# A change to a kernel

A Trainium2 kernel in Tile. Each change is traced through the code before it is run; then its result is given, and at the end why.

## The inputs

The reference program's inputs, by name, type and shape:

~~~text
x: float32 [64, 256, 320]
ctx_2048: float32 [64, 77, 512]
fside_S_0: float32 [256]
L0_xattn_Wq: float32 [320, 320]
L0_xattn_Wk: float32 [320, 512]
L0_xattn_Wv: float32 [320, 512]
L0_xattn_Wk_ip: float32 [320, 512]
L0_xattn_Wv_ip: float32 [320, 512]
L0_xattn_Wo: float32 [320, 320]
L0_xattn_bo: float32 [320]
L1_xattn_W_q: float32 [320, 320]
L1_xattn_W_k: float32 [512, 320]
L1_xattn_W_v: float32 [512, 320]
L1_xattn_W_k_ip: float32 [512, 320]
L1_xattn_W_v_ip: float32 [512, 320]
L1_xattn_W_out: float32 [320, 320]
L1_xattn_b_out: float32 [320]
~~~

## The kernel

This version passes the check below.

~~~python
from contextlib import ExitStack
import concourse.bass as bass
import concourse.tile as tile
from concourse import mybir
from concourse.masks import make_identity
from concourse._compat import with_exitstack
F32 = mybir.dt.float32
AF = mybir.ActivationFunctionType
ALU = mybir.AluOpType
AX = mybir.AxisListType
PSUM = bass.MemoryType.PSUM
H = 20
D = 16
C = 320
E = 512
S = 256
T = 77
NIP = 4
TT = T - NIP
P = 128
KE = E // P
PAD = 32
CP = H * PAD
HALF = 64
CH = (0, 128, 192)
CK = C + HALF
GV = T + D + 1
UNITS = ((0, 0), (0, 1), (1, 0), (1, 1), (2, 0))
NU = 2 * len(UNITS)
LAG = NU + 3
SCALE = D**-0.5
SEM = 0.5
EPS = 1e-12
@with_exitstack
def tile_two_cross_attentions(ctx: ExitStack, tc: tile.TileContext, a: dict, out: bass.AP):
    nc = tc.nc
    x_in, c_in, cip_in = a["x"], a["ctx"], a["ctx_ip"]
    NB = x_in.shape[1] // S
    NP = NB // 2
    S2 = 2 * S
    const = ctx.enter_context(tc.tile_pool(name="const", bufs=1))
    big = ctx.enter_context(tc.tile_pool(name="big", bufs=2))
    sp = ctx.enter_context(tc.tile_pool(name="sp", bufs=2))
    small = ctx.enter_context(tc.tile_pool(name="small", bufs=4))
    psc = ctx.enter_context(tc.tile_pool(name="psc", bufs=2, space=PSUM))
    dram = ctx.enter_context(tc.tile_pool(name="dram", bufs=1, space=bass.MemoryType.DRAM))
    ptr = ctx.enter_context(tc.tile_pool(name="ptr", bufs=2, space=PSUM))
    pms = ctx.enter_context(tc.tile_pool(name="pms", bufs=2, space=PSUM))
    def load_chan(name):
        w = const.tile([P, 3, C], F32, tag=name, name=name)
        nc.vector.memset(w[:HALF, 2, :], 0.0)
        nc.sync.dma_start(w[:, :2, :], a[name][: 2 * P, :].rearrange("(i p) c -> p i c", p=P))
        nc.sync.dma_start(w[HALF:, 2, :], a[name][2 * P :, :])
        return w
    def load_out(name):
        w = const.tile([P, 3, C], F32, tag=name, name=name)
        nc.vector.memset(w[:HALF, 2, :], 0.0)
        for h in range(H):
            r = h % 8 * D + HALF * (h >= 16)
            nc.sync.dma_start(w[r : r + D, h // 8, :], a[name][h * PAD : h * PAD + D, :])
        return w
    def load_ctx_weight(name, into=None):
        w = const.tile([P, KE, C], F32, tag=name, name=name) if into is None else into
        nc.sync.dma_start(w, a[name].rearrange("(k p) c -> p k c", p=P))
        return w
    def load_key_weight(name, into=None):
        w = const.tile([P, KE, CK], F32, tag=name, name=name) if into is None else into
        rows = a[name].rearrange("(k p) c -> p k c", p=P)
        nc.sync.dma_start(w[:, :, :C], rows)
        nc.sync.dma_start(w[:, :, C:], rows[:, :, C - HALF :])
        return w
    def load_bias(name):
        w = const.tile([P, 3], F32, tag=name, name=name)
        for i, c0 in enumerate(CH):
            nc.sync.dma_start(w[:, i : i + 1], a[name][c0 : c0 + P, :])
        return w
    cts, xts = {}, {}
    def load_context(p):
        ct = cts[p] = big.tile([P, KE, 2, T], F32, tag="ct", name=f"ct{p}", bufs=3)
        nc.sync.dma_start(
            ct.rearrange("p k b t -> p k (b t)"),
            c_in[:, 2 * p * T : 2 * (p + 1) * T].rearrange("(k p) t -> p k t", p=P),
        )
    def load_x(p):
        xt = xts[p] = big.tile([P, 3, S2], F32, tag="x", name=f"x{p}", bufs=3)
        for i, c0 in enumerate(CH):
            nc.sync.dma_start(xt[:, i, :], x_in[c0 : c0 + P, p * S2 : (p + 1) * S2])
    wk, wv, wq, wo, bo = [None] * 2, [None] * 2, [None] * 2, [None] * 2, [None] * 2
    wk[0] = load_key_weight("wk0")
    load_context(0)
    load_x(0)
    wq[0], wv[0] = load_chan("wq0"), load_ctx_weight("wv0")
    wkip = big.tile([P, KE, CK], F32, tag="x", name="wkip", bufs=3)
    wvip = big.tile([P, KE, C], F32, tag="x", name="wvip", bufs=3)
    cip = big.tile([P, KE, NIP * NB], F32, tag="q1", name="cip")
    wk[1], wv[1] = load_key_weight("wk1"), load_ctx_weight("wv1")
    load_ctx_weight("wvip1", wvip)
    load_key_weight("wkip1", wkip)
    nc.sync.dma_start(cip, cip_in.rearrange("(k p) t -> p k t", p=P))
    wo[0], bo[0] = load_out("wo0"), load_bias("bo0")
    wq[1] = load_chan("wq1")
    wo[1], bo[1] = load_out("wo1"), load_bias("bo1")
    smask = const.tile([P, 2], F32, tag="smask", name="smask")
    nc.sync.dma_start(smask, a["smask"])
    ident = const.tile([P, P], F32, tag="ident", name="ident")
    make_identity(nc, ident)
    ones = const.tile([P, P], F32, tag="ones", name="ones")
    nc.vector.memset(ones, 1.0)
    def blocks(name, rows, n, width):
        m = const.tile([P, n], F32, tag=name, name=name)
        nc.gpsimd.memset(m, 1.0)
        nc.gpsimd.affine_select(
            out=m[:rows], in_=m[:rows], pattern=[[-width, n]], compare_op=ALU.is_ge,
            fill=0.0, base=0, channel_multiplier=1,
        )
        nc.gpsimd.affine_select(
            out=m[:rows], in_=m[:rows], pattern=[[width, n]], compare_op=ALU.is_ge,
            fill=0.0, base=width - 1, channel_multiplier=-1,
        )
        return m
    head_mask = blocks("head_mask", P, 8, D)
    nc.gpsimd.tensor_add(head_mask[:, :4], head_mask[:, :4], head_mask[:, 4:])
    ip_mask = blocks("ip_mask", H * NIP, H, NIP)
    vpad = [const.tile([T, H // 2, 3, D], F32, tag=f"v{b}", name=f"v{b}") for b in range(2)]
    gv = [const.tile([TT, H, GV], F32, tag=f"gv{b}", name=f"gv{b}") for b in range(2)]
    for b in range(2):
        nc.vector.memset(vpad[b], 0.0)
        nc.vector.memset(gv[b][:, :, GV - 1 :], 1.0)
    vip_rows = dram.tile([NIP * NB, C], F32, tag="vip_rows", name="vip_rows")
    kipT = const.tile([P, 3, NIP * NB], F32, tag="kipT", name="kipT")
    rip = const.tile([P, NIP * NB], F32, tag="rip", name="rip")
    def image_tokens():
        for i in range(3):
            ps = pms.tile([P, 512], F32, tag="ms", name=f"kip_ps{i}")
            for k in range(KE):
                nc.tensor.matmul(
                    ps[:, : NIP * NB], wkip[:, k, i * P : (i + 1) * P], cip[:, k, :],
                    start=(k == 0), stop=(k == KE - 1),
                )
            nc.scalar.copy(kipT[:, i, :], ps[:, : NIP * NB])
        for r0 in range(0, NIP * NB, P):
            n = min(P, NIP * NB - r0)
            ps = pms.tile([P, 512], F32, tag="ms", name=f"vip_ps{r0}")
            for k in range(KE):
                nc.tensor.matmul(
                    ps[:n, :C], cip[:, k, r0 : r0 + n], wvip[:, k, :], start=(k == 0), stop=(k == KE - 1)
                )
            rows = small.tile([P, C], F32, tag="num", name=f"vip_rows{r0}", bufs=2)
            nc.scalar.copy(rows[:n], ps[:n, :C])
            nc.sync.dma_start(vip_rows[r0 : r0 + n, :], rows[:n])
        sq = wkip.rearrange("p k c -> p (k c)")[:, : KE * NIP * NB].rearrange("p (k t) -> p k t", k=KE)
        nc.vector.tensor_mul(sq, cip, cip)
        ps = pms.tile([P, 512], F32, tag="ms", name="ss_ps")
        for k in range(KE):
            nc.tensor.matmul(ps[:, : NIP * NB], ones, sq[:, k, :], start=(k == 0), stop=(k == KE - 1))
        nc.vector.tensor_scalar_max(rip, ps[:, : NIP * NB], EPS * EPS)
        nc.scalar.activation(rip, rip, AF.Sqrt)
        nc.vector.reciprocal(rip, rip)
    kTs, kbds, qs, vips, aTs = {}, {}, {}, {}, {}
    def keys(l, p, i):
        nt = (T, TT)[l]
        if i == 0:
            kTs[l] = big.tile([P, 3, 2, T], F32, tag=f"kT{l}", name=f"kT{l}_{p}", bufs=1)
        kT = kTs[l]
        ps = pms.tile([P, 512], F32, tag="ms", name=f"k_ps{l}_{p}_{i}")
        pv = ps[:, : 2 * nt].rearrange("p (b t) -> p b t", b=2)
        for k in range(KE):
            nc.tensor.matmul(
                pv, wk[l][:, k, i * P : (i + 1) * P], cts[p][:, k, :, :nt], start=(k == 0), stop=(k == KE - 1)
            )
        nc.scalar.copy(kT[:, i, :, :nt], pv)
        if i < 2:
            return
        if l:
            nc.gpsimd.tensor_copy(
                kT[:, :, :, nt:],
                kipT[:, :, 2 * p * NIP : 2 * (p + 1) * NIP].rearrange("p i (b t) -> p i b t", b=2),
            )
    def keys_by_head(l, p, b):
        kbd = kbds[l, b] = big.tile([P, 3, 4, T], F32, tag=f"kbd{l}", name=f"kbd{l}_{p}_{b}")
        full = [P, 3, 4, T]
        nc.gpsimd.tensor_tensor(
            kbd,
            kTs[l][:, :, b, :].unsqueeze(2).broadcast_to(full),
            head_mask[:, :4].unsqueeze(1).unsqueeze(3).broadcast_to(full),
            ALU.mult,
        )
    def values(l, p, b):
        nt = (T, TT)[l]
        ps = pms.tile([P, 512], F32, tag="ms", name=f"v_ps{l}_{p}_{b}")
        for k in range(KE):
            nc.tensor.matmul(
                ps[:nt, :C], cts[p][:, k, b, :nt], wv[l][:, k, :], start=(k == 0), stop=(k == KE - 1)
            )
        if l:
            nc.scalar.copy(
                gv[b][:, :, T : T + D], ps[:nt, :C].rearrange("p (h d) -> p h d", d=D)
            )
            return
        v = ps[:nt, :C].rearrange("p (j e d) -> p j e d", e=2, d=D)
        for e in range(2):
            nc.scalar.copy(vpad[b][:nt, :, 2 * e, :], v[:, :, e, :])
    def image_values(p, b):
        n, r0 = H * NIP, (2 * p + b) * NIP
        vip = vips[p, b] = big.tile([n, C], F32, tag="vip", name=f"vip{p}_{b}", bufs=3)
        for h in range(H):
            nc.sync.dma_start(vip[h * NIP : (h + 1) * NIP, :], vip_rows[r0 : r0 + NIP, :])
        v = vip.rearrange("p (h d) -> p h d", d=D)
        nc.gpsimd.tensor_tensor(v, v, ip_mask[:n].unsqueeze(2).broadcast_to([n, H, D]), ALU.mult)
    def gram(p, b):
        ct = cts[p]
        ps = pms.tile([P, 512], F32, tag="ms", name=f"g_ps{p}_{b}")
        for k in range(KE):
            nc.tensor.matmul(ps[:TT, :T], ct[:, k, b, :TT], ct[:, k, b, :], start=(k == 0), stop=(k == KE - 1))
        g = small.tile([TT, T], F32, tag="gram", name=f"gram{p}_{b}", bufs=2)
        nc.vector.tensor_copy(g[:, :TT], ps[:TT, :TT])
        t0 = (2 * p + b) * NIP
        nc.vector.tensor_mul(g[:, TT:], ps[:TT, TT:T], rip[:TT, t0 : t0 + NIP])
        nc.gpsimd.tensor_copy(gv[b][:, :, :T], g.unsqueeze(1).broadcast_to([TT, H, T]))
    def queries(l, p, m):
        xt = xts[p]
        ps = pms.tile([P, 512], F32, tag="ms", name=f"q_ps{l}_{p}_{m}")
        if m < 2:
            if m == 0:
                qs[l, p] = (
                    big.tile([P, 2, S2], F32, tag=f"q{l}", name=f"q{l}_{p}"),
                    big.tile([P, 2, P], F32, tag=f"qs{l}", name=f"qs{l}_{p}"),
                )
            for i in range(3):
                nc.tensor.matmul(
                    ps, wq[l][:, i, m * P : (m + 1) * P], xt[:, i, :], start=(i == 0), stop=(i == 2)
                )
            nc.scalar.copy(qs[l, p][0][:, m, :], ps)
            return
        for i in range(3):
            for s in range(2):
                nc.tensor.matmul(
                    ps[s * HALF : (s + 1) * HALF, :S].rearrange("p (b t) -> p b t", b=2),
                    wq[l][:, i, C - HALF :],
                    xt[:, i, :].rearrange("p (b s t) -> p b s t", b=2, s=2)[:, :, s, :],
                    start=(i == 0), stop=(i == 2),
                )
        nc.scalar.copy(qs[l, p][1].rearrange("p b t -> p (b t)"), ps[:, :S])
    def project(l, p, m):
        aT, xt = aTs[l, p], xts[p]
        ps = pms.tile([P, 512], F32, tag="ms", name=f"o_ps{l}_{p}_{m}")
        for k in range(3):
            nc.tensor.matmul(ps, wo[l][:, k, CH[m] : CH[m] + P], aT[:, k, :], start=(k == 0), stop=(k == 2))
        nc.vector.scalar_tensor_tensor(
            xt[:, m, :], ps, bo[l][:, m : m + 1], xt[:, m, :], ALU.add, ALU.add
        )
        if l:
            r0, c0 = (HALF, 2 * P) if m == 2 else (0, CH[m])
            nc.sync.dma_start(out[c0 : c0 + P - r0, p * S2 : (p + 1) * S2], xt[r0:, m, :])
    def eight(t, b, u):
        part, s = UNITS[u]
        if part == 2:
            return t[:, b, :, 16:]
        return t[:, b, s, 8 * part : 8 * part + 8].rearrange("p (j g) ... -> p j g ...", j=2)
    stats = {}
    ws, pts = {}, {}
    def scores(l, p, b, u):
        nt = (T, TT)[l]
        name = f"{l}_{p}_{b}{u}"
        part, s = UNITS[u]
        q, kbd = qs[l, p], kbds[l, b]
        if l and (b, u) == (0, 0):
            stats[p] = (
                small.tile([P, 2, 2, H, NIP], F32, tag="att", name=f"att{p}", bufs=2),
                big.tile([P, 2, 2, H, NIP + D + 1], F32, tag="sums", name=f"sums{p}", bufs=2),
                small.tile([P, 2, 2, H], F32, tag="nrm", name=f"nrm{p}", bufs=2),
            )
        ps = psc.tile([P, 2, 512], F32, tag="sc", name=f"sc{name}")
        for j in range(2):
            r0, t0 = j * HALF, b * S + s * P
            rows = q[1][r0 : r0 + HALF, b, :] if part == 2 else q[0][r0 : r0 + HALF, part, t0 : t0 + P]
            nc.tensor.matmul(
                ps[:, j, : 4 * T], rows, kbd[r0 : r0 + HALF, part].rearrange("p g t -> p (g t)"),
                start=True, stop=True,
            )
        sc = ps[:, :, : 4 * T].rearrange("p j (g t) -> p j g t", t=T)
        mx = small.tile([P, 2, 4], F32, tag="mx", name=f"mx{name}")
        nc.vector.tensor_reduce(mx, sc[:, :, :, :nt], AX.X, ALU.max)
        w = ws[l] = sp.tile([P, 2, 4, T], F32, tag=f"w{l}", name=f"w{name}")
        nc.vector.tensor_tensor(
            w[:, :, :, :nt], sc[:, :, :, :nt], mx.unsqueeze(3).broadcast_to([P, 2, 4, nt]), ALU.subtract
        )
        if l:
            nc.scalar.copy(eight(stats[p][0], b, u), sc[:, :, :, nt:])
    def exponential(l):
        wt = ws[l][:, :, :, : (T, TT)[l]]
        nc.scalar.activation(wt, wt, AF.Exp, scale=SCALE)
    def normalize(g):
        w = ws[0]
        sm = small.tile([P, 2, 4], F32, tag="sm", name=f"sm{g}")
        nc.vector.tensor_reduce(sm, w, AX.X, ALU.add)
        nc.vector.reciprocal(sm, sm)
        nc.gpsimd.tensor_tensor(w, w, sm.unsqueeze(3).broadcast_to([P, 2, 4, T]), ALU.mult)
    def transposed(l, p, b, u, w):
        nt = (T, TT)[l]
        part, s = UNITS[u]
        if l:
            pt = pts[l] = sp.tile([TT, 8, P], F32, tag="pt1", name=f"pt1_{p}_{b}_{u}")
        for j in range(2):
            ps = ptr.tile([P, 4, P], F32, tag="tr", name=f"tr{l}_{p}_{b}{u}_{j}")
            for i in range(4):
                nc.tensor.transpose(ps[:nt, i, :], w[:, j, i, :nt], ident)
            if l:
                to = pt[:, 4 * j : 4 * j + 4, :]
            else:
                four, at = (4, j) if part == 2 else (2 * part + j, s)
                if at == 0:
                    pts[0, four] = sp.tile([T, 4, S], F32, tag="pt0", name=f"pt0_{p}_{b}_{four}", bufs=4)
                to = pts[0, four][:, :, at * P : (at + 1) * P]
            nc.scalar.copy(to, ps[:nt])
    def semantics(p, b, u, w):
        _, sums, nrm = stats[p]
        ps = psc.tile([P, 2, 512], F32, tag="sc", name=f"sem{p}_{b}{u}")
        part, _ = UNITS[u]
        for j in range(2):
            for i in range(4):
                h = 16 + i if part == 2 else 8 * part + 4 * j + i
                nc.tensor.matmul(
                    ps[:, j, i * GV : (i + 1) * GV], pts[1][:, 4 * j + i, :], gv[b][:, h, :],
                    start=True, stop=True,
                )
        sm = ps[:, :, : 4 * GV].rearrange("p j (g t) -> p j g t", t=GV)
        nc.scalar.copy(eight(sums, b, u), sm[:, :, :, TT:])
        prod = sp.tile([P, 2, 4, TT], F32, tag="prod", name=f"prod{p}_{b}{u}", bufs=1)
        nc.vector.tensor_tensor(prod, sm[:, :, :, :TT], w[:, :, :, :TT], ALU.mult)
        nc.vector.tensor_reduce(eight(nrm, b, u), prod, AX.X, ALU.add)
    def attend(p, b, parts):
        if (0, p) not in aTs:
            aTs[0, p] = big.tile([P, 3, S2], F32, tag="aT0", name=f"aT0_{p}", bufs=1)
        ps = pms.tile([P, 512], F32, tag="ms", name=f"pv{p}_{b}_{parts[0]}")
        for n, i in enumerate(parts):
            for e in range(2):
                for j in range(4):
                    pair = CH[i] // PAD + j
                    nc.tensor.matmul(
                        ps[j * PAD : (j + 1) * PAD, n * S : (n + 1) * S],
                        vpad[b][:, pair, e : e + 2, :].rearrange("p e d -> p (e d)"),
                        pts[0, pair // 2][:, pair % 2 * 2 + e, :],
                        start=(e == 0), stop=(e == 1),
                    )
        n = len(parts)
        nc.scalar.copy(
            aTs[0, p][:, parts[0] : parts[0] + n, b * S : (b + 1) * S],
            ps[:, : n * S].rearrange("p (n t) -> p n t", n=n),
        )
    recs = {}
    def text_output(p, b):
        sums = stats[p][1]
        if b == 0:
            recs[p] = small.tile([P, 2, 2, H], F32, tag="rec", name=f"rec{p}", bufs=2)
            aTs[1, p] = big.tile([P, 3, S2], F32, tag="aT1", name=f"aT1_{p}", bufs=1)
        rec = recs[p]
        nc.vector.reciprocal(rec[:, b], sums[:, b, :, :, NIP + D])
        an = big.tile([P, 2, H, D], F32, tag="an", name=f"an{p}_{b}", bufs=1)
        for s in range(2):
            nc.gpsimd.tensor_tensor(
                an[:, s], sums[:, b, s, :, NIP : NIP + D],
                rec[:, b, s].unsqueeze(2).broadcast_to([P, H, D]), ALU.mult,
            )
        return an
    def text_transposed(p, b, an):
        for s in range(2):
            ps = ptr.tile([P, 4, P], F32, tag="tr", name=f"atr{p}_{b}{s}")
            for i in range(3):
                nc.tensor.transpose(ps[:, i, :], an[:, s].rearrange("p h d -> p (h d)")[:, CH[i] : CH[i] + P], ident)
            t0 = b * S + s * P
            nc.scalar.copy(aTs[1, p][:, :, t0 : t0 + P], ps[:, :3])
    def image_weights(p):
        att, sums, nrm = stats[p]
        flat = "p b s h -> p (b s h)"
        num = small.tile([P, 2, 2, H, NIP], F32, tag="num", name=f"num{p}", bufs=2)
        n3 = num.rearrange("p b s h t -> p (b s h) t")
        s3, a3 = (t.rearrange("p b s h t -> p (b s h) t") for t in (sums, att))
        r, rec = nrm.rearrange(flat), recs[p].rearrange(flat)
        nc.vector.tensor_mul(r, r, rec)
        nc.vector.tensor_mul(r, r, rec)
        nc.vector.tensor_scalar_max(r, r, EPS * EPS)
        nc.scalar.activation(r, r, AF.Sqrt)
        nc.vector.reciprocal(r, r)
        nc.vector.tensor_mul(r, r, rec)
        full = [P, 4 * H, NIP]
        nc.vector.tensor_mul(n3, s3[:, :, :NIP], r.unsqueeze(2).broadcast_to(full))
        nc.vector.scalar_tensor_tensor(n3, n3, SEM / SCALE, a3, ALU.mult, ALU.add)
        mx = small.tile([P, 4 * H], F32, tag="imx", name=f"imx{p}", bufs=2)
        nc.vector.tensor_reduce(mx, n3, AX.X, ALU.max)
        nc.vector.tensor_sub(n3, n3, mx.unsqueeze(2).broadcast_to(full))
        nc.scalar.activation(n3, n3, AF.Exp, scale=SCALE)
        nc.vector.tensor_reduce(mx, n3, AX.X, ALU.add)
        nc.vector.reciprocal(mx, mx)
        m4 = mx.rearrange("p (b s h) -> p b s h", b=2, s=2)
        nc.vector.tensor_mul(m4, m4, smask.unsqueeze(1).unsqueeze(3).broadcast_to([P, 2, 2, H]))
        nc.vector.tensor_mul(n3, n3, mx.unsqueeze(2).broadcast_to(full))
        return num
    def image_transposed(p, num):
        n = H * NIP
        ps = ptr.tile([P, 4, P], F32, tag="tr", name=f"itr{p}")
        for b in range(2):
            for s in range(2):
                nc.tensor.transpose(ps[:n, 2 * b + s, :], num[:, b, s].rearrange("p h t -> p (h t)"), ident)
        wT = big.tile([n, S2], F32, tag="iwT", name=f"iwT{p}", bufs=1)
        nc.scalar.copy(wT, ps[:n].rearrange("p j t -> p (j t)"))
        return wT
    def image_attend(p, wT, i):
        ps = pms.tile([P, 512], F32, tag="ms", name=f"ipv{p}_{i}")
        for b in range(2):
            nc.tensor.matmul(
                ps[:, b * S : (b + 1) * S], vips[p, b][:, CH[i] : CH[i] + P],
                wT[:, b * S : (b + 1) * S], start=True, stop=True,
            )
        aT = aTs[1, p]
        nc.vector.tensor_add(aT[:, i, :], ps, aT[:, i, :])
    made = {}
    def fillers(k, p):
        f = ([], [])
        def add(half, q, fn, *args):
            if 0 <= q < NP:
                f[half].append((fn, args))
        if k == 0:
            add(0, p - 1, gram, p - 1, 0)
            add(0, p - 1, values, 1, p - 1, 0)
            add(1, p - 1, project, 0, p - 1, 0)
        elif k == 1:
            add(0, p - 1, project, 0, p - 1, 1)
            add(1, p - 1, project, 0, p - 1, 2)
            add(1, p, keys_by_head, 0, p, 1)
        elif k == 2:
            add(0, p - 1, queries, 1, p - 1, 0)
            add(1, p - 1, queries, 1, p - 1, 1)
            add(1, p - 1, queries, 1, p - 1, 2)
        elif k == 3:
            add(0, p + 1, keys, 0, p + 1, 0)
            add(0, p, values, 0, p, 1)
            add(1, p + 1, keys, 0, p + 1, 1)
            add(1, p + 1, keys, 0, p + 1, 2)
        elif k == 4:
            add(0, p - 1, keys_by_head, 1, p - 1, 1)
            add(0, p - 1, gram, p - 1, 1)
            add(0, p - 1, values, 1, p - 1, 1)
            add(1, p - 2, lambda: made.update(wT=image_transposed(p - 2, made["num"])))
            for i in range(3):
                add(1, p - 2, lambda i=i: image_attend(p - 2, made["wT"], i))
        elif k == 5:
            add(0, p - 2, project, 1, p - 2, 0)
            add(1, p - 2, project, 1, p - 2, 1)
        elif k == 6:
            add(0, p - 2, project, 1, p - 2, 2)
            add(1, p + 1, load_x, p + 1)
            add(1, p + 1, keys_by_head, 0, p + 1, 0)
            add(1, p + 1, values, 0, p + 1, 0)
        elif k == 7:
            for i in range(3):
                add(i > 0, p, keys, 1, p, i)
            for b in range(2):
                add(1, p, image_values, p, b)
        elif k == 8:
            add(0, p + 1, queries, 0, p + 1, 0)
            add(1, p, keys_by_head, 1, p, 0)
        else:
            add(0, p + 1, queries, 0, p + 1, 1)
            add(1, p + 1, queries, 0, p + 1, 2)
        return f
    def unit(g):
        return (g // NU, g % NU // len(UNITS), g % len(UNITS)) if 0 <= g < NP * NU else None
    for i in range(3):
        keys(0, 0, i)
    keys_by_head(0, 0, 0)
    values(0, 0, 0)
    for m in range(3):
        queries(0, 0, m)
    image_tokens()
    an = []
    last0 = last1 = None
    for g in range(NP * NU + LAG + 4):
        p, k = divmod(g, NU)
        if k == 0 and p + 1 < NP:
            load_context(p + 1)
        first, second = fillers(k, p)
        now0, now1 = unit(g), unit(g - LAG)
        if now0:
            scores(0, *now0)
        if now1:
            scores(1, *now1)
        if last1:
            transposed(1, *last1)
        if now0:
            exponential(0)
        for fn, args in first:
            fn(*args)
        if last0:
            transposed(0, *last0)
        if now1:
            exponential(1)
        if now0:
            normalize(g)
        for args in an:
            text_transposed(*args)
        an = []
        if last1:
            q, b, u, w = last1
            semantics(q, b, u, w)
            if u == len(UNITS) - 1:
                an.append((q, b, text_output(q, b)))
                if b:
                    made["num"] = image_weights(q)
        if last0:
            q, b, u, _ = last0
            if u == 1:
                attend(q, b, (0,))
            elif u == len(UNITS) - 1:
                attend(q, b, (1, 2))
        for fn, args in second:
            fn(*args)
        last0 = (*now0, ws[0]) if now0 else None
        last1 = (*now1, ws[1]) if now1 else None
def kernel(**inputs):
    import numpy as np
    import concourse.bacc as bacc
    from concourse.bass_utils import run_bass_kernel_spmd
    given = {k: np.asarray(v) for k, v in inputs.items()}
    nb = given["x"].shape[0]
    ctx_rows = given["ctx_2048"].reshape(nb * T, E)
    ip_rows = given["ctx_2048"][:, TT:, :].reshape(nb * NIP, E)
    def padded(w):
        rows = np.zeros((H, PAD, C), w.dtype)
        rows[:, :D] = w.reshape(H, D, C)
        return rows.reshape(CP, C)
    laid = {
        "x": given["x"].reshape(nb * S, C).T,
        "ctx": ctx_rows.T,
        "ctx_ip": ip_rows.T,
        "smask": given["fside_S_0"].reshape(S // P, P).T,
        "wq0": given["L0_xattn_Wq"].T,
        "wk0": given["L0_xattn_Wk"].T,
        "wv0": given["L0_xattn_Wv"].T,
        "wo0": padded(given["L0_xattn_Wo"].T),
        "bo0": given["L0_xattn_bo"].reshape(C, 1),
        "wq1": given["L1_xattn_W_q"],
        "wk1": given["L1_xattn_W_k"],
        "wv1": given["L1_xattn_W_v"],
        "wkip1": given["L1_xattn_W_k_ip"],
        "wvip1": given["L1_xattn_W_v_ip"],
        "wo1": padded(given["L1_xattn_W_out"]),
        "bo1": given["L1_xattn_b_out"].reshape(C, 1),
    }
    nc = bacc.Bacc("TRN2", target_bir_lowering=False, num_devices=1)
    arrays, aps = {}, {}
    for name, v in laid.items():
        v = np.ascontiguousarray(v)
        arrays[f"in_{name}_dram"] = v
        aps[name] = nc.dram_tensor(
            f"in_{name}_dram", v.shape, mybir.dt.from_np(v.dtype), kind="ExternalInput"
        ).ap()
    out = nc.dram_tensor("out_0_dram", (C, nb * S), F32, kind="ExternalOutput").ap()
    with tile.TileContext(nc) as tc:
        tile_two_cross_attentions(tc, aps, out)
    r = run_bass_kernel_spmd(nc, [arrays], core_ids=[0])
    got = r.results[0]["out_0_dram"]
    return np.ascontiguousarray(got.T).reshape(nb, S, C)
~~~

## The check

Each version is built for the chip and then run in the instruction-level simulator with its race detector on. The run must end, and the outputs must be finite and agree with the reference within bounds. A version can fail by a data race, a semaphore race, a deadlock, NaN or inf, wrong values, a read of memory that it has not written, or a refusal by the build. The simulator fills memory that was never written with NaN and refuses most reads of bytes that still belong to an earlier tile. Tile gives a tile its slot at its first write; tiles of one tag take their slots in the order in which the code first writes them, while other ready work may be reordered; a deadlock over slots is found when the kernel is built.

## Change 1, to the kernel above

~~~diff
--- before.py
+++ after.py
@@ -25,6 +25,10 @@
 CH = (0, 128, 192)
 CK = C + HALF
 GV = T + D + 1
+M = 64
+GR = GV - M
+R0, R1 = T - M, TT - M
+SLOTS = H + 4
 UNITS = ((0, 0), (0, 1), (1, 0), (1, 1), (2, 0))
 NU = 2 * len(UNITS)
 LAG = NU + 3
@@ -92,7 +96,7 @@
     wq[0], wv[0] = load_chan("wq0"), load_ctx_weight("wv0")
     wkip = big.tile([P, KE, CK], F32, tag="x", name="wkip", bufs=3)
     wvip = big.tile([P, KE, C], F32, tag="x", name="wvip", bufs=3)
-    cip = big.tile([P, KE, NIP * NB], F32, tag="q1", name="cip")
+    cip = big.tile([P, KE, NIP * NB], F32, tag="q1", name="cip", bufs=1)
     wk[1], wv[1] = load_key_weight("wk1"), load_ctx_weight("wv1")
     load_ctx_weight("wvip1", wvip)
     load_key_weight("wkip1", wkip)
@@ -121,12 +125,34 @@
     head_mask = blocks("head_mask", P, 8, D)
     nc.gpsimd.tensor_add(head_mask[:, :4], head_mask[:, :4], head_mask[:, 4:])
     ip_mask = blocks("ip_mask", H * NIP, H, NIP)
-    vpad = [const.tile([T, H // 2, 3, D], F32, tag=f"v{b}", name=f"v{b}") for b in range(2)]
-    gv = [const.tile([TT, H, GV], F32, tag=f"gv{b}", name=f"gv{b}") for b in range(2)]
+    half = blocks("half", P, 2, M)
+    rest0 = blocks("rest0", 8 * R0, 8, R0)
+    rest1 = const.tile([P, 2, 4], F32, tag="rest1", name="rest1")
+    nc.gpsimd.memset(rest1, 1.0)
+    for sign in (1, -1):
+        nc.gpsimd.affine_select(
+            out=rest1, in_=rest1, pattern=[[-sign * M, 2], [-sign * R1, 4]], compare_op=ALU.is_ge,
+            fill=0.0, base=0 if sign > 0 else R1 - 1, channel_multiplier=sign,
+        )
+    nc.gpsimd.tensor_add(rest1[:, 0], rest1[:, 0], rest1[:, 1])
+    rest1 = rest1[:, 0]
+    gv = [const.tile([P, 3, 4, GV], F32, tag=f"gv{b}", name=f"gv{b}") for b in range(2)]
+    gr = [const.tile([P, 3, 4, GR], F32, tag=f"gr{b}", name=f"gr{b}") for b in range(2)]
     for b in range(2):
-        nc.vector.memset(vpad[b], 0.0)
-        nc.vector.memset(gv[b][:, :, GV - 1 :], 1.0)
+        nc.vector.memset(gv[b][:, :, :, GV - 1 :], 1.0)
+        nc.vector.memset(gr[b], 0.0)
+        nc.gpsimd.tensor_copy(
+            gr[b][:, :, :, GR - 1 :], rest1.unsqueeze(1).unsqueeze(3).broadcast_to([P, 3, 4, 1])
+        )
+    v_rest = [const.tile([P, C], F32, tag=f"v_rest{b}", name=f"v_rest{b}") for b in range(2)]
+    g_rest = [const.tile([P, R0], F32, tag=f"g_rest{b}", name=f"g_rest{b}") for b in range(2)]
+    for t in (*v_rest, *g_rest):
+        nc.vector.memset(t, 0.0)
+    parts1 = [const.tile([P, 5, 2, M], F32, tag=f"parts1{i}", name=f"parts1{i}") for i in range(2)]
+    for t in parts1:
+        nc.vector.memset(t[:, 4], 0.0)
     vip_rows = dram.tile([NIP * NB, C], F32, tag="vip_rows", name="vip_rows")
+    v_rows = {}
     kipT = const.tile([P, 3, NIP * NB], F32, tag="kipT", name="kipT")
     rip = const.tile([P, NIP * NB], F32, tag="rip", name="rip")
     def image_tokens():
@@ -185,21 +211,77 @@
             head_mask[:, :4].unsqueeze(1).unsqueeze(3).broadcast_to(full),
             ALU.mult,
         )
+    def value_rows(i):
+        r0 = i * P
+        n = min(P, NB * T - r0)
+        cf = sp.tile([P, KE, P], F32, tag="cf", name=f"cf{i}", bufs=1)
+        nc.sync.dma_start(cf[:, :, :n], c_in[:, r0 : r0 + n].rearrange("(k p) t -> p k t", p=P))
+        rows = sp.tile([P, 2, C], F32, tag="vs", name=f"vs{i}", bufs=1)
+        for l in range(2):
+            ps = pms.tile([P, 512], F32, tag="ms", name=f"v_ps{l}_{i}")
+            for k in range(KE):
+                nc.tensor.matmul(ps[:n, :C], cf[:, k, :n], wv[l][:, k, :], start=(k == 0), stop=(k == KE - 1))
+            nc.scalar.copy(rows[:n, l, :], ps[:n, :C])
+        v_rows[i] = dram.tile([P, 2, C], F32, tag="v_rows", name=f"v_rows{i}", bufs=8)
+        nc.sync.dma_start(v_rows[i][:n], rows[:n])
+    def from_rows(to, l, p, b, t0, t1):
+        r0 = (2 * p + b) * T
+        at, end = r0 + t0, r0 + t1
+        while at < end:
+            i, r = divmod(at, P)
+            n = min(P - r, end - at)
+            o = at - r0 - t0
+            nc.sync.dma_start(to[o : o + n, :], v_rows[i][r : r + n, l, :])
+            at += n
+    v0s = {}
     def values(l, p, b):
         nt = (T, TT)[l]
-        ps = pms.tile([P, 512], F32, tag="ms", name=f"v_ps{l}_{p}_{b}")
-        for k in range(KE):
-            nc.tensor.matmul(
-                ps[:nt, :C], cts[p][:, k, b, :nt], wv[l][:, k, :], start=(k == 0), stop=(k == KE - 1)
-            )
+        rem = nt - M
+        vm = small.tile([P, C], F32, tag="vm", name=f"vm{l}_{p}_{b}", bufs=2)
+        vr = v_rest[b] if l else small.tile([8 * rem, C], F32, tag="vr", name=f"vr{p}_{b}", bufs=2)
+        for e in range(2):
+            from_rows(vm[e * M : (e + 1) * M, :], l, p, b, 0, M)
+        for i in range(8):
+            r = i // 4 * M + i % 4 * rem if l else i * rem
+            from_rows(vr[r : r + rem, :], l, p, b, M, nt)
         if l:
-            nc.scalar.copy(
-                gv[b][:, :, T : T + D], ps[:nt, :C].rearrange("p (h d) -> p h d", d=D)
+            full = [M, 2, 4, D]
+            for j in range(2):
+                rows = slice(j * M, (j + 1) * M)
+                m, r = (
+                    t[rows, : 16 * D].rearrange("p (i j g d) -> p j i g d", j=2, g=4, d=D)[:, j] for t in (vm, vr)
+                )
+                nc.gpsimd.tensor_copy(gv[b][rows, :2, :, T : T + D], m)
+                nc.gpsimd.tensor_tensor(
+                    gr[b][rows, :2, :, T - M : T - M + D], r,
+                    rest1[rows].unsqueeze(1).unsqueeze(3).broadcast_to(full), ALU.mult,
+                )
+            m, r = (t[:, 16 * D :].rearrange("p (g d) -> p g d", d=D) for t in (vm, vr))
+            nc.gpsimd.tensor_copy(gv[b][:, 2, :, T : T + D], m)
+            nc.gpsimd.tensor_tensor(
+                gr[b][:, 2, :, T - M : T - M + D], r, rest1.unsqueeze(2).broadcast_to([P, 4, D]), ALU.mult
             )
             return
-        v = ps[:nt, :C].rearrange("p (j e d) -> p j e d", e=2, d=D)
-        for e in range(2):
-            nc.scalar.copy(vpad[b][:nt, :, 2 * e, :], v[:, :, e, :])
+        v0, vr0 = v0s[b] = (
+            small.tile([P, H // 2, 2, D], F32, tag="v0", name=f"v0_{p}_{b}", bufs=2),
+            small.tile([8 * rem, SLOTS, D], F32, tag="vr0", name=f"vr0_{p}_{b}", bufs=2),
+        )
+        nc.gpsimd.tensor_tensor(
+            v0, vm.rearrange("p (j e d) -> p j e d", e=2, d=D),
+            half.unsqueeze(1).unsqueeze(3).broadcast_to([P, H // 2, 2, D]), ALU.mult,
+        )
+        n = 8 * rem
+        v = vr[:n].rearrange("p (h d) -> p h d", d=D)
+        nc.gpsimd.tensor_tensor(
+            vr0[:, :16].rearrange("p (i g) d -> p i g d", g=8),
+            v[:, :16].rearrange("p (i g) d -> p i g d", g=8),
+            rest0[:n].unsqueeze(1).unsqueeze(3).broadcast_to([n, 2, 8, D]), ALU.mult,
+        )
+        nc.gpsimd.tensor_tensor(
+            vr0[:, 16:].rearrange("p (i g) d -> p i g d", g=4),
+            v[:, 16:].unsqueeze(1).broadcast_to([n, 2, 4, D]),
+            rest0[:n].rearrange("p (i g) -> p i g", g=4).unsqueeze(3).broadcast_to([n, 2, 4, D]), ALU.mult,
+        )
     def image_values(p, b):
         n, r0 = H * NIP, (2 * p + b) * NIP
         vip = vips[p, b] = big.tile([n, C], F32, tag="vip", name=f"vip{p}_{b}", bufs=3)
@@ -212,18 +294,34 @@
         ps = pms.tile([P, 512], F32, tag="ms", name=f"g_ps{p}_{b}")
         for k in range(KE):
             nc.tensor.matmul(ps[:TT, :T], ct[:, k, b, :TT], ct[:, k, b, :], start=(k == 0), stop=(k == KE - 1))
-        g = small.tile([TT, T], F32, tag="gram", name=f"gram{p}_{b}", bufs=2)
-        nc.vector.tensor_copy(g[:, :TT], ps[:TT, :TT])
-        t0 = (2 * p + b) * NIP
-        nc.vector.tensor_mul(g[:, TT:], ps[:TT, TT:T], rip[:TT, t0 : t0 + NIP])
-        nc.gpsimd.tensor_copy(gv[b][:, :, :T], g.unsqueeze(1).broadcast_to([TT, H, T]))
+        r = rip[:TT, (2 * p + b) * NIP : (2 * p + b + 1) * NIP]
+        g = small.tile([P, T], F32, tag="gram", name=f"gram{p}_{b}", bufs=2)
+        rows = small.tile([TT, R0], F32, tag="gram_rest", name=f"gram_rest{p}_{b}", bufs=2)
+        nc.scalar.copy(g[:M, :M], ps[:M, :M])
+        nc.scalar.copy(rows[:, :R1], ps[:TT, M:TT])
+        nc.vector.tensor_mul(rows[:, R1:], ps[:TT, TT:T], r)
+        nc.gpsimd.tensor_scalar_mul(g[:M, M:TT], rows[:M, :R1], 2.0)
+        nc.gpsimd.tensor_copy(g[:M, TT:], rows[:M, R1:])
+        nc.sync.dma_start(g[M:, :], g[:M, :])
+        gx = g_rest[b]
+        for i in range(8):
+            r0 = i // 4 * M + i % 4 * R1
+            nc.sync.dma_start(gx[r0 : r0 + R1, :], rows[M:TT, :])
+        nc.gpsimd.tensor_copy(
+            gv[b][:, :, :, :T], g.unsqueeze(1).unsqueeze(1).broadcast_to([P, 3, 4, T])
+        )
+        full = [P, 3, 4, R0]
+        nc.gpsimd.tensor_tensor(
+            gr[b][:, :, :, :R0], gx.unsqueeze(1).unsqueeze(1).broadcast_to(full),
+            rest1.unsqueeze(1).unsqueeze(3).broadcast_to(full), ALU.mult,
+        )
     def queries(l, p, m):
         xt = xts[p]
         ps = pms.tile([P, 512], F32, tag="ms", name=f"q_ps{l}_{p}_{m}")
         if m < 2:
             if m == 0:
                 qs[l, p] = (
-                    big.tile([P, 2, S2], F32, tag=f"q{l}", name=f"q{l}_{p}"),
+                    big.tile([P, 2, S2], F32, tag=f"q{l}", name=f"q{l}_{p}", bufs=1),
                     big.tile([P, 2, P], F32, tag=f"qs{l}", name=f"qs{l}_{p}"),
                 )
             for i in range(3):
@@ -281,68 +379,121 @@
         sc = ps[:, :, : 4 * T].rearrange("p j (g t) -> p j g t", t=T)
         mx = small.tile([P, 2, 4], F32, tag="mx", name=f"mx{name}")
         nc.vector.tensor_reduce(mx, sc[:, :, :, :nt], AX.X, ALU.max)
-        w = ws[l] = sp.tile([P, 2, 4, T], F32, tag=f"w{l}", name=f"w{name}")
+        w = ws[l] = sp.tile([P, 2, 4, T], F32, tag=f"w{l}", name=f"w{name}", bufs=2 - l)
         nc.vector.tensor_tensor(
             w[:, :, :, :nt], sc[:, :, :, :nt], mx.unsqueeze(3).broadcast_to([P, 2, 4, nt]), ALU.subtract
         )
         if l:
             nc.scalar.copy(eight(stats[p][0], b, u), sc[:, :, :, nt:])
-    def exponential(l):
-        wt = ws[l][:, :, :, : (T, TT)[l]]
-        nc.scalar.activation(wt, wt, AF.Exp, scale=SCALE)
+    def exponential(l, g):
+        w = ws[l]
+        if not l:
+            nc.scalar.activation(w, w, AF.Exp, scale=SCALE)
+            return
+        two = ws[l] = parts1[g % 2]
+        nc.scalar.activation(two[:, :4].rearrange("p i j t -> p j i t"), w[:, :, :, :M], AF.Exp, scale=SCALE)
+        nc.scalar.activation(
+            two[:, 4, :, : 4 * R1].rearrange("p j (i t) -> p j i t", t=R1), w[:, :, :, M:TT], AF.Exp, scale=SCALE
+        )
     def normalize(g):
         w = ws[0]
         sm = small.tile([P, 2, 4], F32, tag="sm", name=f"sm{g}")
         nc.vector.tensor_reduce(sm, w, AX.X, ALU.add)
         nc.vector.reciprocal(sm, sm)
-        nc.gpsimd.tensor_tensor(w, w, sm.unsqueeze(3).broadcast_to([P, 2, 4, T]), ALU.mult)
+        two = ws[0] = sp.tile([P, 8 * T], F32, tag="parts0", name=f"parts0_{g}")
+        w, sm = (t.rearrange("p j g ... -> p (j g) ...") for t in (w, sm))
+        for t0, t1 in ((0, M), (M, T)):
+            nc.gpsimd.tensor_tensor(
+                two[:, 8 * t0 : 8 * t1].rearrange("p (h t) -> p h t", h=8), w[:, :, t0:t1],
+                sm.unsqueeze(2).broadcast_to([P, 8, t1 - t0]), ALU.mult,
+            )
     def transposed(l, p, b, u, w):
-        nt = (T, TT)[l]
+        n = P if l else 8 * R0
         part, s = UNITS[u]
+        flat = w.rearrange("p i j t -> p (i j t)") if l else w
+        ps = ptr.tile([P, 4, P], F32, tag="tr", name=f"tr{l}_{p}_{b}{u}")
+        pr = ptr.tile([P, 4, P], F32, tag="tr", name=f"rtr{l}_{p}_{b}{u}")
+        for i in range(4):
+            nc.tensor.transpose(ps[:, i, :], flat[:, i * P : (i + 1) * P], ident)
+        nc.tensor.transpose(pr[:n, 0, :], flat[:, 4 * P : 4 * P + n], ident)
         if l:
-            pt = pts[l] = sp.tile([TT, 8, P], F32, tag="pt1", name=f"pt1_{p}_{b}_{u}")
-        for j in range(2):
-            ps = ptr.tile([P, 4, P], F32, tag="tr", name=f"tr{l}_{p}_{b}{u}_{j}")
-            for i in range(4):
-                nc.tensor.transpose(ps[:nt, i, :], w[:, j, i, :nt], ident)
-            if l:
-                to = pt[:, 4 * j : 4 * j + 4, :]
-            else:
-                four, at = (4, j) if part == 2 else (2 * part + j, s)
-                if at == 0:
-                    pts[0, four] = sp.tile([T, 4, S], F32, tag="pt0", name=f"pt0_{p}_{b}_{four}", bufs=4)
-                to = pts[0, four][:, :, at * P : (at + 1) * P]
-            nc.scalar.copy(to, ps[:nt])
+            pts[1] = (
+                sp.tile([P, 4, P], F32, tag="pt1", name=f"pt1_{p}_{b}_{u}"),
+                sp.tile([n, P], F32, tag="pr1", name=f"pr1_{p}_{b}_{u}"),
+            )
+            nc.scalar.copy(pts[1][0], ps)
+            nc.scalar.copy(pts[1][1], pr[:n, 0, :])
+            return
+        if s == 0:
+            pts[0, part] = (
+                sp.tile([P, 4, S], F32, tag="pt0", name=f"pt0_{p}_{b}_{part}", bufs=3),
+                sp.tile([n, S], F32, tag="pr0", name=f"pr0_{p}_{b}_{part}", bufs=3),
+            )
+        pt, rt = pts[0, part]
+        if part == 2:
+            nc.scalar.copy(
+                pt[:, :2, :].rearrange("p l (s t) -> p s l t", s=2), ps.rearrange("p (s l) t -> p s l t", s=2)
+            )
+        else:
+            nc.scalar.copy(pt[:, :, s * P : (s + 1) * P], ps)
+        nc.scalar.copy(rt[:, s * P : (s + 1) * P], pr[:n, 0, :])
     def semantics(p, b, u, w):
         _, sums, nrm = stats[p]
+        pt, rt = pts[1]
         ps = psc.tile([P, 2, 512], F32, tag="sc", name=f"sem{p}_{b}{u}")
         part, _ = UNITS[u]
+        for i in range(4):
+            for j in range(2):
+                rows = slice(j * M, (j + 1) * M)
+                nc.tensor.matmul(
+                    ps[:, j, i * GV : (i + 1) * GV], pt[rows, i, :], gv[b][rows, part, i, :],
+                    start=(i == 0), stop=False,
+                )
         for j in range(2):
-            for i in range(4):
-                h = 16 + i if part == 2 else 8 * part + 4 * j + i
-                nc.tensor.matmul(
-                    ps[:, j, i * GV : (i + 1) * GV], pts[1][:, 4 * j + i, :], gv[b][:, h, :],
-                    start=True, stop=True,
-                )
+            rows = slice(j * M, j * M + 4 * R1)
+            nc.tensor.matmul(
+                ps[:, j, : 4 * GV].rearrange("p (g d) -> p g d", d=GV)[:, :, M:], rt[rows, :], gr[b][rows, part],
+                start=False, stop=True,
+            )
         sm = ps[:, :, : 4 * GV].rearrange("p j (g t) -> p j g t", t=GV)
         nc.scalar.copy(eight(sums, b, u), sm[:, :, :, TT:])
         prod = sp.tile([P, 2, 4, TT], F32, tag="prod", name=f"prod{p}_{b}{u}", bufs=1)
-        nc.vector.tensor_tensor(prod, sm[:, :, :, :TT], w[:, :, :, :TT], ALU.mult)
+        nc.vector.tensor_tensor(
+            prod[:, :, :, :M], sm[:, :, :, :M], w[:, :4].rearrange("p i j t -> p j i t"), ALU.mult
+        )
+        nc.vector.tensor_tensor(
+            prod[:, :, :, M:], sm[:, :, :, M:TT],
+            w[:, 4, :, : 4 * R1].rearrange("p j (i t) -> p j i t", t=R1), ALU.mult,
+        )
         nc.vector.tensor_reduce(eight(nrm, b, u), prod, AX.X, ALU.add)
     def attend(p, b, parts):
         if (0, p) not in aTs:
             aTs[0, p] = big.tile([P, 3, S2], F32, tag="aT0", name=f"aT0_{p}", bufs=1)
         ps = pms.tile([P, 512], F32, tag="ms", name=f"pv{p}_{b}_{parts[0]}")
+        vm, vr = v0s[b]
         for n, i in enumerate(parts):
-            for e in range(2):
-                for j in range(4):
-                    pair = CH[i] // PAD + j
-                    nc.tensor.matmul(
-                        ps[j * PAD : (j + 1) * PAD, n * S : (n + 1) * S],
-                        vpad[b][:, pair, e : e + 2, :].rearrange("p e d -> p (e d)"),
-                        pts[0, pair // 2][:, pair % 2 * 2 + e, :],
-                        start=(e == 0), stop=(e == 1),
-                    )
+            pairs = range(CH[i] // PAD, CH[i] // PAD + 4)
+            def place(j, t0=0, nt=S):
+                return ps[j * PAD : (j + 1) * PAD, n * S + t0 : n * S + t0 + nt]
+            for j, pair in enumerate(pairs):
+                nc.tensor.matmul(
+                    place(j), vm[:, pair].rearrange("p e d -> p (e d)"), pts[0, pair // 4][0][:, pair % 4, :],
+                    start=(n == 0), stop=False,
+                )
+            for s in range(2):
+                for j, pair in enumerate(pairs):
+                    if pair >= 8:
+                        s0 = 2 * pair + 4 * s
+                        nc.tensor.matmul(
+                            place(j, s * P, P), vr[:, s0 : s0 + 2].rearrange("p e d -> p (e d)"),
+                            pts[0, 2][1][:, :P], start=False,
+                            stop=(n == len(parts) - 1 and s == 1),
+                        )
+                    elif s == 0:
+                        nc.tensor.matmul(
+                            place(j), vr[:, 2 * pair : 2 * pair + 2].rearrange("p e d -> p (e d)"),
+                            pts[0, pair // 4][1], start=False, stop=(n == len(parts) - 1),
+                        )
         n = len(parts)
         nc.scalar.copy(
             aTs[0, p][:, parts[0] : parts[0] + n, b * S : (b + 1) * S],
@@ -423,6 +574,7 @@
         if k == 0:
             add(0, p - 1, gram, p - 1, 0)
             add(0, p - 1, values, 1, p - 1, 0)
+            add(0, p, rows_for, p + 1)
             add(1, p - 1, project, 0, p - 1, 0)
         elif k == 1:
             add(0, p - 1, project, 0, p - 1, 1)
@@ -464,11 +616,15 @@
             add(0, p + 1, queries, 0, p + 1, 1)
             add(1, p + 1, queries, 0, p + 1, 2)
         return f
+    def rows_for(p):
+        while len(v_rows) * P < min(NB, 2 * (p + 1)) * T:
+            value_rows(len(v_rows))
     def unit(g):
         return (g // NU, g % NU // len(UNITS), g % len(UNITS)) if 0 <= g < NP * NU else None
     for i in range(3):
         keys(0, 0, i)
     keys_by_head(0, 0, 0)
+    rows_for(0)
     values(0, 0, 0)
     for m in range(3):
         queries(0, 0, m)
@@ -488,13 +644,13 @@
         if last1:
             transposed(1, *last1)
         if now0:
-            exponential(0)
+            exponential(0, g)
         for fn, args in first:
             fn(*args)
         if last0:
             transposed(0, *last0)
         if now1:
-            exponential(1)
+            exponential(1, g)
         if now0:
             normalize(g)
         for args in an:
~~~

### Trace

1. Hunks in order.
- Constants: GV = 94, M = 64, GR = 30, R0 = 13, R1 = 9, SLOTS = 24.
- `cip` and `q{l}` go to `bufs=1`.
- New masks `half`, `rest0`, `rest1`; `gv` becomes [P,3,4,94]; new `gr`, `v_rest`, `g_rest`, `parts1`; `vpad` removed.
- `value_rows`/`from_rows`: values staged in DRAM tag "v_rows", bufs 8; `values` rebuilds operands on GpSimd.
- `gram`: split at token 64, SBUF-to-SBUF DMAs.
- `w1` gets bufs 1; `exponential` and `normalize` write split layouts.
- `transposed`: five transposes in two "tr" tiles.
- `semantics`, `attend`: accumulation groups over "sc" and "ms" banks.
- `rows_for` at k == 0 and in the prologue.

2. Masks. `rest1`, sign +1: p − 64j − 9i ≥ 0; sign −1: 8 − p + 64j + 9i ≥ 0. After the add, partitions 9i..9i+8 and 64+9i..72+9i carry 1 in column i. `rest0` covers rows 0..103 and is only read as `[:n]`, n = 104. `v_rest` and `g_rest` rows 36..63 and 100..127 stay at their memset 0, so the masked products are finite.

3. `v_rows` lifetime. A pair spans 154 rows. `rows_for(p+1)` runs at k = 0 of p, after `values(1, p-1, 0)`, up to row 154(p+2). `values(0, p+1, 0)` at k = 6 needs those rows and finds them. The oldest reader still to come is `values(1, p-1, 1)` at k = 4, from row 154p − 77: a span of 385 rows, at most 4 tiles. At p = 0 `rows_for(1)` gives 3 tiles. A short last tile is read only below `NB*T`.

4. Single-slot tags. `q0_{p+1}` is first written in `first` at k = 8 of p, the copy `qs[l, p][0][:, 0, :]`. Units at k = 8, 9 are b = 1, u = 3 and 4. `scores(0)` of u = 3 precedes `first`; u = 4 is part 2 and reads only `q[1]`. But `queries(0, p+1, 0)` replaces key `(0, p+1)`, so `qs[0, p]` is intact. For q1, with LAG 13, pair p−1's units run from k = 3 of p to k = 2 of p+1. At k = 2, now1 is (p−2, 1, 4), reading only `qs1`; u = 3 ran at k = 1. `cip` is released by `image_tokens` in the prologue. `w1` is read by `exponential(1)` in the step that writes it. No slot cycle arises.

5. `parts1[g % 2]` is written at g, read at g+1 by `transposed` and `semantics`, rewritten at g+2. `t[:, 4]` is memset, so columns 36..63 of the fifth transpose are zero. In `semantics(p−2,1,4)` at k = 3, `gv[1]` is read before its rewrite at k = 4; `gv[0]` is rewritten at k = 0 of p+1, after u = 4 of b = 0 finished at k = 8. `v0` has 2 slots: `v0s[0]` is rewritten at k = 6 after `attend(q,0,(1,2))` at k = 5; `v0s[1]` at k = 3 after its last use at k = 0.

6. `pt0`, bufs 3. Parts 0, 1, 2 are all live at `attend((1,2))`; the next part 0 takes the first slot, whose last reader `attend((0,))` is long past. CH[2]//32 = 6 gives pairs 6..9: pair 8, 9 read `pts[0,2][0][:, 0:2]`, the only slices written. For part 2, `rt[:, :P]` alone is written and alone read (`pts[0, 2][1][:, :P]`); s0 = 16+4s, 18+4s picks slot 16 + 4s + g, whose mask column is 4s + g, the score row of token half s. Indices agree.

7. Accumulation in `attend`. The Trainium skill, PSUM — Partial Sum Buffer, says a start clears the bits of the whole bank on the written quadrants only. For n = 0 each j starts its own quadrant; n = 1 uses `start=False` on columns 256..511, whose bits that start cleared, so it overwrites. Rest matmuls add. Question: the stop flags. With parts (1,2), n = 0 never stops; n = 1 stops j = 0, 1 at s = 0 and j = 2, 3 at s = 1, one stop per quadrant, last in it. The 104-row and 128-row operands all start at partition 0, one row position.

8. Accumulation in `semantics`. Bank j: i = 0 starts on all 128 partitions, i = 1..3 overwrite columns up to 376, the rest matmul adds on columns 64..93 of each group. All writes to bank j use rows from j·64: one row position per bank, K = 64 then K = 36; j = 0 and 1 go to different banks. The final output is a strided [P,4,30] view, moving `gr[b][rows, part]` [36,4,30], matching shapes; the passing code already wrote a multi-dim `pv`, though contiguous, and strided outputs are described as legal. Values: nrm = wmGmm wm + 2 wm Gmr wr + wr Grr wr; the factor 2.0 on `g[:M, M:TT]` covers the omitted Grm term, and `gr[..., :9]` holds Grr from `rows[M:TT]`. Columns 9..12, 13..28, 29 carry cosine, values, ones. In `values`, `[:, j]` picks head 8i + 4j + g, as `eight` expects.

9. `gram`. `rip[:TT]` and `ps[:TT]` start at partition 0; one PSUM input. GpSimd reads SBUF only. ScalarE and VectorE share the bank and Tile serialises them. `g[M:]` is filled by DMA before the broadcast read.

10. SBUF, bytes per partition; cip = 64·NB.
- const: wk 12288, wv 10240, wq/wo 15360, ident/ones 1024, gv 9024, gr 2880, v_rest 2560, parts1 5120, small masks about 400: 58900, plus kipT/rip 64·NB.
- big: ct 7392, x 18432, q 8192, qs 4096, kT 3712, kbd 14848, vip 3840, sums 13440, aT 12288, an 2560, iwT 2048: 90850.
- sp: w0 4928, w1 2464, parts0 4928, cf 2048, vs 2560, pt1 4096, pr1 1024, pt0 12288, pr0 3072, prod 2336: 39750.
- small: num 2560, att 2560, nrm/rec/imx 1920, gram 640, gram_rest 128, vm/vr/v0 7680, vr0 3072, mx/sm 256: 18820.
The sum is about 208300, plus 2048 at NB = 32: near 210400. The Trainium skill, SBUF — State Buffer, gives about 208 KiB = 212992. At NB = 32 about 2.5 KiB remain; NB = 64 would add 2048 more and still just fit, as would `sq`, which caps 16·NB at 1536. PSUM stays 4 + 2 + 2 banks.

11. "tr" slots. `ps` and `pr` take both slots; each is released by a ScalarE copy depending only on its own transposes and on `pt` slots freed by earlier matmuls. No cycle.

12. Weighing. No certain fault appears. Residual risks: the SBUF margin depending on NB and padding, and the `start=False` first writes. The riskiest access is the n = 1 write in `attend`, closed by `start=(n == 0)` clearing the bank per quadrant. The forecast is a pass.

Verdict before the run: it passes the check (chance of passing: 66 in 100).

### Result

The version passed the check. It also gave the right result on a Trainium2 chip.

## Why change 1 passed

A near version read memory that it had not written, or went out of bounds:

~~~text
RuntimeError: Attempt to read data for sbuf tensor vr1_0_0_819 (id: 130) accessed memory that's potentially conflicting with
  - vr0_0_1_454 (line 237, id: 74)
~~~

From that version to this one:

~~~diff
--- before.py
+++ after.py
@@ -145,4 +145,8 @@
             gr[b][:, :, :, GR - 1 :], rest1.unsqueeze(1).unsqueeze(3).broadcast_to([P, 3, 4, 1])
         )
+    v_rest = [const.tile([P, C], F32, tag=f"v_rest{b}", name=f"v_rest{b}") for b in range(2)]
+    g_rest = [const.tile([P, R0], F32, tag=f"g_rest{b}", name=f"g_rest{b}") for b in range(2)]
+    for t in (*v_rest, *g_rest):
+        nc.vector.memset(t, 0.0)
     parts1 = [const.tile([P, 5, 2, M], F32, tag=f"parts1{i}", name=f"parts1{i}") for i in range(2)]
     for t in parts1:
@@ -235,5 +239,5 @@
         rem = nt - M
         vm = small.tile([P, C], F32, tag="vm", name=f"vm{l}_{p}_{b}", bufs=2)
-        vr = small.tile([P, C], F32, tag="vr", name=f"vr{l}_{p}_{b}", bufs=2)
+        vr = v_rest[b] if l else small.tile([8 * rem, C], F32, tag="vr", name=f"vr{p}_{b}", bufs=2)
         for e in range(2):
             from_rows(vm[e * M : (e + 1) * M, :], l, p, b, 0, M)
@@ -300,5 +304,5 @@
         nc.gpsimd.tensor_copy(g[:M, TT:], rows[:M, R1:])
         nc.sync.dma_start(g[M:, :], g[:M, :])
-        gx = small.tile([P, R0], F32, tag="gram_x", name=f"gram_x{p}_{b}", bufs=2)
+        gx = g_rest[b]
         for i in range(8):
             r0 = i // 4 * M + i % 4 * R1
@@ -376,5 +380,5 @@
         mx = small.tile([P, 2, 4], F32, tag="mx", name=f"mx{name}")
         nc.vector.tensor_reduce(mx, sc[:, :, :, :nt], AX.X, ALU.max)
-        w = ws[l] = sp.tile([P, 2, 4, T], F32, tag=f"w{l}", name=f"w{name}")
+        w = ws[l] = sp.tile([P, 2, 4, T], F32, tag=f"w{l}", name=f"w{name}", bufs=2 - l)
         nc.vector.tensor_tensor(
             w[:, :, :, :nt], sc[:, :, :, :nt], mx.unsqueeze(3).broadcast_to([P, 2, 4, nt]), ALU.subtract
~~~

The weak spot is the layer-1 remainder operand. In `values` with `l` set, `rem` = 9 and `r = i // 4 * M + i % 4 * rem` fills rows 0..35 and 64..99 only, yet the products with `rest1` read `t[rows, : 16 * D]` over 64-row halves and `t[:, 16 * D :]` over all 128 partitions. Rows 36..63 and 100..127 are read and never loaded. `gram` has the same gap: `gx[r0 : r0 + R1, :]` fills the same 72 rows and `gx` is broadcast over `[P, 3, 4, R0]`.

`vr = v_rest[b] if l else ...`, `gx = g_rest[b]` and `nc.vector.memset(t, 0.0)` close it: the tiles are `const`, zeroed once, and the gap rows are never rewritten. For layer 0, `vr` is `[8 * rem, C]` = 104 rows, all loaded by `i * rem`.

In the near version `vr` was a rotating `[P, C]` tile of tag "vr". The message names `vr1_0_0` read over bytes of `vr0_0_1`, the layer-0 tile of that tag (line 237 is the `vr = small.tile(...)` line of the near version), whose loads of rows 0..103 still lay in gap rows 36..63 and 100..103. The deciding rule is the check's: most reads of bytes that still belong to an earlier tile are refused, this one among them, whatever mask follows. The `gram_x` gap was likely a second such fault (not run past the first). The near version was not run on a chip.

The trace in hindsight. The forecast was right. Step 2 decided it: rows 36..63 and 100..127 of `v_rest` and `g_rest` stay at their memset 0. Step 5 holds on a recount of the units. Step 6 is false on "Parts 0, 1, 2 are all live at `attend((1,2))`": that call reads pairs 4..9, so only parts 1 and 2, and part 0 was last read by `attend((0,))`; the three slots suffice either way. Step 10 holds: `cip` shares the 4096-byte slot of tag "q1" and fits it up to NB = 64, so only `kipT`/`rip` add 64·NB, 2048 at NB = 32 and 4096 at NB = 64. The build and chip run settle the SBUF fit and the `start=False` first writes.

To carry over. When a change packs short row groups into a 128-partition operand and masks the gaps by multiplication, list which partitions the loads write and check that the gap rows are zeroed under the same tile before the full-partition read; a rotating tile of a shared tag does not give that.
